# A change to a kernel

A Trainium2 kernel in raw Bass. Each change is traced through the code before it is run; then its result is given, and at the end why.

## The inputs

From the reference program:

~~~python
kernel_name = 'mk_gnn_ffn_d1_gnn_r8_0d09bc'
_drawn_inputs = setup_inputs
def setup_inputs(seed: int=0):
    np.random.seed(seed)
    _w = jnp.asarray
    def _rec_inputs():
        import jax
        import jax.numpy as jnp
        _gk = jax.random.key(seed)
        x = -0.000125 + 0.9999 * jax.random.normal(jax.random.fold_in(_gk, 1), (8192, 512), jnp.float32)
        src = jax.random.randint(jax.random.fold_in(_gk, 2), (131072,), 0, 8192, jnp.int32)
        dst = jax.random.randint(jax.random.fold_in(_gk, 3), (131072,), 0, 8192, jnp.int32)
        _o = jnp.argsort(dst, stable=True)
        src = src[_o]
        dst = dst[_o]
        edge_weight = jax.random.uniform(jax.random.fold_in(_gk, 12), (131072,), jnp.float32, 0.0, 0.999998)
        return (x, src, dst, edge_weight)
    x, src, dst, edge_weight = _rec_inputs()
    def _L0_gnn_setup():
        import jax, jax.numpy as jnp
        import numpy as np
        N_NODES = 8192
        N_EDGES = 65536
        FEAT_DIM = 512
        EMBED_DIM = 512
        key = jax.random.key(seed)
        k1, k2, k3, k4, k5 = jax.random.split(key, 5)
        x = jax.random.normal(k1, (N_NODES, FEAT_DIM), dtype=jnp.float32)
        limit = float(np.sqrt(6.0 / (EMBED_DIM + FEAT_DIM)))
        weight = jax.random.uniform(k2, (EMBED_DIM, FEAT_DIM), dtype=jnp.float32, minval=-limit, maxval=limit)
        row = jax.random.randint(k3, (N_EDGES,), 0, N_NODES, dtype=jnp.int64)
        col = jax.random.randint(k4, (N_EDGES,), 0, N_NODES, dtype=jnp.int64)
        vals = jax.random.uniform(k5, (N_EDGES,), dtype=jnp.float32)
        return {'x': x, 'weight': weight, 'row': row, 'col': col, 'vals': vals}
    _L0_gnn_all = _L0_gnn_setup()
    _L0_gnn_in = {k: v for k, v in _L0_gnn_all.items() if k in ('weight',)}
    del _L0_gnn_all
    def _L0_ffn_setup():
        import jax, jax.numpy as jnp
        import numpy as np
        MARK_AX = 0
        OP_MUL = 1
        OPCODE_BASE = 2
        ALU_LO, ALU_HI = (64, 80)
        AX_CARRY_LO, AX_CARRY_HI = (96, 112)
        OUTPUT_LO, OUTPUT_HI = (128, 144)
        NIB_A, NIB_B, RESULT, OP_START = (0, 1, 2, 3)
        GE_DIM = 160
        N_POS = 8
        N_LAYERS = 7
        OPCODE = 27
        def _decode_nibble(x16):
            return jnp.argmax(x16 > 0.5, axis=-1).astype(x16.dtype)
        key = jax.random.key(seed)
        k1, k2, k3 = jax.random.split(key, 3)
        x_bd = jax.random.uniform(k1, (4, 1024, 512), dtype=jnp.float32)
        W = jax.random.normal(k2, (N_LAYERS, GE_DIM, GE_DIM), dtype=jnp.float32) * 0.05
        b = jax.random.normal(k3, (N_LAYERS, GE_DIM), dtype=jnp.float32) * 0.01
        return {'x_bd': x_bd, 'W': W, 'b': b}
    _L0_ffn_all = _L0_ffn_setup()
    _L0_ffn_in = {k: v for k, v in _L0_ffn_all.items() if k in ('W', 'b')}
    del _L0_ffn_all
    return {'x': x, 'src': src, 'dst': dst, 'edge_weight': edge_weight, 'L0_gnn_weight': _L0_gnn_in['weight'], 'L0_ffn_W': _L0_ffn_in['W'], 'L0_ffn_b': _L0_ffn_in['b']}
def setup_inputs(seed=0):
    import zlib
    import numpy as np
    out = dict(_drawn_inputs(seed))
    spreads = {}
    factors = {}
    for name, (base, spread) in spreads.items():
        noise = np.random.default_rng([zlib.crc32(name.encode()), seed]).standard_normal(out[name].shape)
        drawn = base * np.exp(spread * noise) if base else spread * noise
        out[name] = jnp.asarray(drawn.astype(out[name].dtype))
    for name, factor in factors.items():
        out[name] = (out[name] * factor).astype(out[name].dtype)
    return out
~~~

## The kernel

This version passes the check below. Parts that the changes do not touch are left out, as marked.

~~~python
from contextlib import ExitStack
import concourse.bass as bass
from concourse import mybir
F32 = mybir.dt.float32
I32 = mybir.dt.int32
I16 = mybir.dt.int16
U16 = mybir.dt.uint16
BF16 = mybir.dt.bfloat16
ALU = mybir.AluOpType
ACT = mybir.ActivationFunctionType
AX_X = mybir.AxisListType.X
def gnn_ffn(nc, x, src, dst, edge_weight, gnn_w, ffn_w, ffn_b, out):
    P = 128
    N, D = x.shape
    E = src.shape[0]
    T = N // P
    KD = D // P
    HALVES = 2
    NC = E // (P * HALVES)
    NS = NC + T - 1
    NSP = NC + T
    AHEAD = 8
    CH = HALVES * NC
    KEY = 13
    QB = (NC * P).bit_length() - 1
    RING = 8
    SR = 8
    AGG = 4
    BEHIND = 2
    TURN_SLOTS = 6
    FFN_AT = 16
    LOADS = 16
    LT = T // LOADS
    L, G = ffn_w.shape[0], ffn_w.shape[1]
    GH = G // 2
    GP = 96
    LH = L - 2
    NT = 4
    QUARTERS = 4
    QT = T // QUARTERS
    SLOTS = QT * P
    GROUPS = QT // NT
    NH = 8
    FIRST_PACK = 2
    GS = 216
    PASSES = -(-SLOTS // GS)
    MARK_AX, OP_MUL, OPVAL = 0, 1, 2 + 27
    IN_A, IN_B, IN_OP, RESULT = 0, 1, 3 + 27, 2
    NIB0, OUT0 = 64, 128
    EPS = 1e-5
    MAGIC = float(3 << 22)
    assert N == 1 << KEY and 1 << QB == NC * P and NC == D and T == 64
    def sort_slots():
        yield "pack", 0, 0
        for k in range(1, QB + 1):
            if k > 7:
                yield "turn", k, 0
                for _ in range(TURN_SLOTS):
                    yield "rest", k, 0
                yield "turned", k, 0
            yield "flip", k, 0
            for j in reversed(range(min(k, 7) if k <= 7 else 7, k) if k > 7 else range(k)):
                yield "keys", k, j
                yield "weights", k, j
            if 7 < k < QB:
                yield "turn", k, 1
                for _ in range(TURN_SLOTS):
                    yield "rest", k, 1
                yield "turned", k, 1
                for j in reversed(range(7)):
                    yield "keys", k, j
                    yield "weights", k, j
        yield "index", 0, 0
        yield "source", 0, 0
        for what in ("maxima", "counts", "rows"):
            yield what + " summed", 0, 0
            for _ in range(TURN_SLOTS):
                yield "rest", 0, 0
            yield what, 0, 0
    TURNS = 2 * (QB - 7) - 1
    assert sum(what == "turn" for what, _, _ in sort_slots()) == TURNS
    def tile_after_turn():
        at, tiles = -8.0, []
        for what, k, _ in sort_slots():
            at += {"pack": 2.0, "flip": 0.4, "keys": 1.1, "weights": 0.9, "turned": 4.0}.get(what, 0.0)
            if what == "turn":
                tiles.append(min(T - 1, max(0, int(at / 4.4))))
        return tiles
    TURN_TILE = tile_after_turn()
    ctx = ExitStack()
    with ctx:
        def sb(name, shape, dt=F32):
            return ctx.enter_context(nc.sbuf_tensor(name, shape, dt))
        def sem(name):
            return ctx.enter_context(nc.semaphore(name))
        h_dram = nc.dram_tensor("h_rows", [N, D], F32, kind="Internal").ap()
        x1 = sb("x1", [P, T, D])
        EARLY = 2 * LH * 2 * GP + 4 * GP + 4 * 2 * GS
        AT_S = RING * D
        AT_EARLY = AT_S + SR * P
        AT_IOTA = AT_EARLY + EARLY
        AT_DATA = AT_IOTA + N // 2
        AT_SORT = AT_DATA + HALVES * 3 * NC
        AT_TAB = AT_SORT + 3 * NC + NC // 2
        REGION = AT_TAB + NSP + (NC + T) // 2
        region = sb("region", [P, REGION])
        def carver(start, end):
            at = [start]
            def carve(n, dt=F32):
                at[0] += n
                assert at[0] <= end, (at[0], end)
                v = region[:, at[0] - n:at[0]]
                return v if dt == F32 else v.bitcast(dt)
            return carve
        carve = carver(0, AT_IOTA)
        w_load = carve(KD * D).rearrange("p (k f) -> p k f", k=KD)
        wT = carve(KD * D).rearrange("p (k f) -> p k f", k=KD)
        xT = carve(2 * D).rearrange("p (s k n) -> p s k n", s=2, k=KD)
        h_out = carve(4 * D).rearrange("p (s f) -> p s f", s=4)
        junk = carve(D).bitcast(BF16).rearrange("p (s f) -> p s f", s=2)
        gathered = region[:, 0:AT_S].rearrange("p (s f) -> p s f", s=RING)
        spread = region[:, AT_S:AT_EARLY].rearrange("p (s n) -> p s n", s=SR)
        carve = carver(AT_EARLY, AT_IOTA)
        all_fwT = carve(2 * LH * 2 * GP)[0:GP, :]
        fwT = all_fwT.rearrange("p (h l e) -> p h l e", h=2, l=LH)
        all_fw_in = carve(4 * GP)[0:GP, :]
        fw_in = all_fw_in.rearrange("p (s e) -> p s e", s=2)
        act_f = carve(4 * 2 * GS)[0:GP, :].rearrange("p (b h n) -> p b h n", b=2, h=2)
        fw_load = act_f.rearrange("p b h n -> p (b h n)")[0:GH, 0:2 * LH * G].rearrange("p (h l d) -> p h l d", h=2, l=LH)
        iota_n = region[:, AT_IOTA:AT_DATA].bitcast(I16)
        carve = carver(AT_DATA, AT_SORT)
        dst_i = [carve(NC, I32) for _ in range(HALVES)]
        src_f = [carve(NC) for _ in range(HALVES)]
        weight = [carve(NC) for _ in range(HALVES)]
        carve = carver(AT_SORT, AT_TAB)
        keys = [carve(NC), carve(NC)]
        rest = carve(NC + NC // 2)
        swaps = [rest[:, i * NC // 2:(i + 1) * NC // 2].bitcast(I32) for i in range(2)]
# ... lines 139 to 166 left out
        carve = carver(AT_IOTA, AT_DATA)
        wide = max(SLOTS + P, PASSES * GS)
        both = carve(wide)
        packed = both[0:GP, :]
# ... lines 171 to 181 left out
        before = sb("before", [P, P])
# ... lines 183 to 204 left out
        psum = ctx.enter_context(nc.psum_tensor("psum", [P, 8 * D], F32))
        def bank(i, n=1):
            return psum[:, i * D:(i + n) * D]
        XT_BANK, LOW_BANK, COUNT_BANK, KEY_BANK, WEIGHT_BANK = 4, 4, 5, 6, 7
        s_w = sem("w_loaded")
        s_edge = [[sem(f"{what}_loaded{g}") for what in ("src", "dst", "weight")] for g in range(HALVES)]
        s_x = [sem(f"x_loaded{i}") for i in range(LOADS)]
        s_const = sem("constants")
        s_v = sem("vector_steps")
# ... lines 214 to 224 left out
        s_mean = sem("x_means_known")
        s_sd, s_rstd = sem("x_deviations"), sem("x_deviations_inverted")
        s_tr, s_tev, s_mm, s_hev = sem("x_transposed"), sem("xT_ready"), sem("multiplied"), sem("h_evacuated")
        s_hst = [sem(f"h_stored{u}") for u in range(4)]
# ... lines 229 to 262 left out
        def counters(eng, *names):
            found = [ctx.enter_context(eng.register(name)) for name in names]
            for register in found:
                eng.reg_mov(register, 0)
            return found
        def at_least(eng, semaphore, value):
            if not (isinstance(value, int) and value == 0):
                eng.wait_ge(semaphore, value)
        def row_of(g):
            return slice(32 * g, 32 * g + 1)
        def placed(eng, walk, g, i):
            first_t, last_t = max(0, i - NC + 1), min(T - 1, i)
            k = 2 * (i % AHEAD)
            return (eng.snap(walk[k], min_val=g * T + 1 + first_t, max_val=g * T + 1 + last_t),
                    eng.snap(walk[k + 1], min_val=g * NC + 1 + i - last_t, max_val=g * NC + 1 + i - first_t))
        SORT_STEPS = {"pack": 2, "flip": 1, "keys": 3, "weights": 3}
        def progress(turn):
            steps = turns = buffer = 0
            for what, _, _ in sort_slots():
                if what == "turn":
                    if turns == turn:
                        break
                    turns += 1
                steps += SORT_STEPS.get(what, 0)
                buffer ^= what == "weights"
            return steps, buffer
        def normalise(eng, h):
            t = slice(h * QT, (h + 1) * QT)
            def wide(a, n):
                return a[:, t].unsqueeze(2).to_broadcast([P, QT, n])
            eng.tensor_tensor(nib, x1[:, t, NIB0:NIB0 + 64], wide(all_mean, 64), ALU.subtract)
            eng.tensor_tensor(picks[:, :, 0:2], x1[:, t, MARK_AX:MARK_AX + 2], wide(all_mean, 2), ALU.subtract)
            eng.tensor_tensor(picks[:, :, 2:3], x1[:, t, OPVAL:OPVAL + 1], wide(all_mean, 1), ALU.subtract
                              ).then_inc(s_norm, 1)
            eng.wait_ge(s_norm, 2 * h + 1)
            eng.tensor_tensor(picks, picks, wide(all_rstd, 3), ALU.mult)
            eng.tensor_tensor(nib, nib, wide(all_rstd, 64), ALU.mult).then_inc(s_norm, 1)
        @block.sync
        def _(sp):
            def load_edges(g):
                for to, given, done_by in zip((src_f[g].bitcast(I32), dst_i[g], weight[g]), (src, dst, edge_weight), s_edge[g]):
                    sp.dma_start(to, given.rearrange("(g p t) -> g p t", g=HALVES, p=P)[g]).then_inc(done_by, 16)
            def load_x(i):
                n = T // LOADS
                sp.dma_start(x1[:, i * n:(i + 1) * n, :],
                             x[i * n * P:(i + 1) * n * P, :].rearrange("(t p) f -> p t f", p=P)).then_inc(s_x[i], 16)
            load_edges(0)
            sp.dma_start(w_load, gnn_w.rearrange("(k p) f -> p k f", p=P)).then_inc(s_w, 16)
            for i in range(LOADS):
                load_x(i)
            load_edges(1)
# ... lines 314 to 316 left out
            def load_ffn():
                sp.wait_ge(s_fz, 4)
                for h in range(2):
                    sp.dma_start(fw_load[:, h, :, :], ffn_w[1:L - 1, h * GH:(h + 1) * GH, :].rearrange("l e d -> e l d")
                                 ).then_inc(s_fw, 16)
                with nc.allow_non_contiguous_dma(reason="columns of the first layer, and the biases: a few hundred words"):
                    for r, s, c in ((0, 0, IN_A), (2, 0, IN_B), (4, 0, IN_OP), (1, 1, IN_A), (3, 1, IN_B), (4, 1, IN_OP)):
                        for h in range(2):
# ... lines 325 to 333 left out
            def landed(c):
                sp.wait_ge(s_gat[c % RING], 16 * (c // RING + 1))
                sp.sem_inc(s_landed, 1)
            def free(c):
                g, i = divmod(c, NC)
                if i == 0:
                    sp.wait_ge(s_tab, g + 1)
                if i % AHEAD == 0:
                    sp.reg_load(ends, chunk_end[row_of(g), i:i + AHEAD])
                sp.wait_ge(s_done, ends[i % AHEAD])
                sp.sem_inc(s_free, 1)
# ... lines 345 to 352 left out
            def store_hots(h):
                for k in range(h * (QT // NH), (h + 1) * (QT // NH)):
                    t = slice(k * NH, (k + 1) * NH)
                    sp.wait_ge(s_hot, k + 1)
                    sp.dma_start(out_v[:, t, 0:late], x1[:, t, 0:late]).then_inc(s_out, 16)
# ... lines 358 to 366 left out
        def _(pool):
# ... lines 368 to 382 left out
            for c in range(CH):
# ... lines 384 to 388 left out
                pool.indirect_dma_start(
                    gathered[:, (c + 1) % RING, :], None, h_dram,
                    bass.IndirectOffsetOnAxis(ap=dst_i[g][:, i:i + 1], axis=0),
                ).then_inc(s_gat[c % RING], 16)
# ... lines 393 to 400 left out
        def _(act):
# ... lines 402 to 404 left out
            def row_sum(a, func, bias, into):
                if sums[0] > 1:
                    act.wait_ge(s_sum, sums[0] - 1)
                act.activation(junk[:, sums[0] % 2, :], a, func, bias=bias, accum_out=into).then_inc(s_sum, 1)
                sums[0] += 1
            for k in range(KD):
                row_sum(w_load[:, k, :], ACT.Copy, 0.0, w_sum[:, k:k + 1])
            act.wait_ge(s_sum, sums[0])
            act.activation(w_sum[:, KD:2 * KD], w_sum[:, 0:KD], ACT.Copy, scale=-1.0 / D).then_inc(s_wmean, 1)
            act.wait_ge(s_wmean, 1)
            for k in range(KD):
                act.activation(w_load[:, k, :], w_load[:, k, :], ACT.Identity, bias=w_sum[:, KD + k:KD + k + 1]
                               ).then_inc(s_wc, 1)
            def x_sums(n):
                act.wait_ge(s_x[n // LT], 16)
                row_sum(x1[:, n, :], ACT.Copy, 0.0, x_sum[:, n:n + 1])
            def x_means(b):
                act.wait_ge(s_sum, sums[0])
                act.activation(x_neg[:, b * LT:(b + 1) * LT], x_sum[:, b * LT:(b + 1) * LT], ACT.Copy, scale=-1.0 / D
                               ).then_inc(s_mean, 1)
                act.wait_ge(s_mean, b + 1)
            def x_squares(n):
                row_sum(x1[:, n, :], ACT.Square, x_neg[:, n:n + 1], x_sq[:, n:n + 1])
            def x_deviations(b):
                act.wait_ge(s_sum, sums[0])
                act.activation(x_sd[:, b * LT:(b + 1) * LT], x_sq[:, b * LT:(b + 1) * LT], ACT.Sqrt, bias=eps[:, 0:1],
                               scale=1.0 / D).then_inc(s_sd, 1)
            def w_out(k):
                act.wait_ge(s_wtr, k + 1)
                act.activation(wT[:, k, :], bank(k), ACT.Copy).then_inc(s_wev, 1)
            def xT_out(n):
                act.wait_ge(s_tr, n + 1)
                if n >= 2:
                    act.wait_ge(s_mm, n - 1)
                act.activation(xT[:, n % 2, :, :].rearrange("p k n -> p (k n)"), bank(XT_BANK + n % 2), ACT.Copy
                               ).then_inc(s_tev, 1)
            def h_rows_out(n):
                act.wait_ge(s_mm, n + 1)
                if n % LT == 0:
                    act.wait_ge(s_rstd, n // LT + 1)
                if n >= 4:
                    act.wait_ge(s_hst[n % 4], 16 * (n // 4))
                act.activation(h_out[:, n % 4, :], bank(n % 4), ACT.Copy, scale=x_rstd[:, n:n + 1]).then_inc(s_hev, 1)
            def turn_out(turn):
                buffer = progress(turn)[1]
                act.wait_ge(s_turn_k[0], turn + 1)
                act.activation(keys[buffer], bank(KEY_BANK), ACT.Copy).then_inc(s_key_in[0], 1)
                act.wait_ge(s_turn_w[0], turn + 1)
                act.activation(weight[0], bank(WEIGHT_BANK), ACT.Copy).then_inc(s_wgt_in[0], 1)
            act.wait_ge(s_v, 1)
            for n in range(LT):
                x_sums(n)
            for k in range(KD):
                w_out(k)
            x_means(0)
            for n in range(LT):
                x_squares(n)
            x_deviations(0)
            for n in range(LT, 2 * LT):
                x_sums(n)
            x_means(1)
            for n in range(T):
                xT_out(n)
                if n:
                    h_rows_out(n - 1)
                    for turn in range(TURNS):
                        if TURN_TILE[turn] == n - 1:
                            turn_out(turn)
                if n + LT < T:
                    x_squares(n + LT)
                if n + 2 * LT < T:
                    x_sums(n + 2 * LT)
                if n % LT == LT - 1:
                    if n + LT < T:
                        x_deviations(n // LT + 1)
                    if n + 2 * LT < T:
                        x_means(n // LT + 2)
            h_rows_out(T - 1)
            for turn in range(TURNS):
                if TURN_TILE[turn] == T - 1:
                    turn_out(turn)
            def seed(u):
                if u >= AGG:
                    act.wait_ge(s_agg, u - AGG + 1)
                act.activation(bank((u + 1) % AGG), x1[:, u % T, :], ACT.Copy).then_inc(s_seed, 1)
            ends = counters(act, *[f"tile_end{k}" for k in range(AHEAD)])
            act.wait_ge(s_hev, T)
            for u in range(AGG):
                seed(u)
            for u in range(HALVES * T):
                g, n = divmod(u, T)
                if n == 0:
                    act.wait_ge(s_tab, g + 1)
                if n % AHEAD == 0:
                    act.reg_load(ends, tile_end[row_of(g), n:n + AHEAD])
                act.wait_ge(s_const, 7)
                act.wait_ge(s_done, ends[n % AHEAD])
                if g < HALVES - 1:
                    act.activation(x1[:, n, :], bank((u + 1) % AGG), ACT.Copy).then_inc(s_agg, 1)
                else:
                    act.activation(x1[:, n, :], bank((u + 1) % AGG), ACT.Copy, accum_out=all_sum[:, n:n + 1]).then_inc(s_agg, 1)
                if u + AGG < HALVES * T:
                    seed(u + AGG)
                if g == HALVES - 1:
                    act.wait_ge(s_agg, u + 1)
                    if n:
                        act.wait_ge(s_ev, 2 * n)
                    act.activation(neg_mean[:, :], all_sum[:, n:n + 1], ACT.Copy, scale=-1.0 / D).then_inc(s_ev, 1)
                    act.wait_ge(s_ev, 2 * n + 1)
                    act.activation(bank(LOW_BANK), x1[:, n, :], ACT.Square, bias=neg_mean[:, 0:1],
                                   accum_out=all_sq[:, n:n + 1]).then_inc(s_ev, 1)
            act.wait_ge(s_ev, 2 * T)
            go, = counters(act, "act_live")
            act.activation(all_sd[:, :], all_sq[:, :], ACT.Sqrt, bias=eps[:, 0:1], scale=1.0 / D).then_inc(s_alldev, 1)
            act.wait_ge(s_fwt, 1)
            for l in range(LH):
                for h in range(2):
                    last = act.activation(fwT[0:GH, h, l, :].rearrange("p (s e) -> p s e", s=2)[:, :, 0:GH],
                                          psum[0:GH, l * D + h * G:l * D + (h + 1) * G].rearrange("p (s e) -> p s e", s=2),
                                          ACT.Copy)
                last.then_inc(s_fwe, 1)
            act.wait_ge(s_fb, 16 * 5)
            base = [ctx.enter_context(act.register(f"abase{i}")) for i in range(NT)]
            layers, single = counters(act, "layers_wanted", "act_alone")
            def pack_tiles(h, g):
                act.wait_ge(s_place, h + 1)
                act.reg_load(base, starts[0:1, h, g * NT:(g + 1) * NT])
                act.wait_ge(s_pk, h * GROUPS + g + 1)
                for i in range(NT):
                    b = act.snap(base[i], min_val=0, max_val=SLOTS)
                    at_least(act, s_pke, h * QT + g * NT + i)
                    act.activation(packed[0:5, bass.ds(b, P)], bank(5 + 2 * (g % 2))[0:5, i * P:(i + 1) * P], ACT.Copy
                                   ).then_inc(s_pke, 1)
            def layers_of_pass(between):
                for l in range(L - 1):
                    act.reg_add(layers, layers, 1)
                    for e in range(2):
                        act.wait_ge(s_fs[e], layers)
                        act.activation(act_f[:, l % 2, e, :], bank(2 * (l % 2) + e)[0:GP, 0:2 * GS], ACT.Relu,
                                       bias=bias[:, e, l:l + 1]).then_inc(s_fa[e], 1)
                    if l in between:
                        with act.If_ne(single, 0):
                            pack_tiles(*between[l])
# ... lines 548 to 563 left out
        def _(dve):
            steps = [0]
            def step(ins):
                steps[0] += 1
                ins.then_inc(s_v, 1)
                dve.wait_ge(s_v, steps[0])
            step(dve.memset(eps[:, :], EPS))
            dve.wait_ge(s_const, 2)
            dve.tensor_copy(part_f[:, :], part_i[:, :])
            step(dve.tensor_scalar(odd_i[:, :], part_i[:, :], 1, None, ALU.bitwise_and))
            step(dve.tensor_scalar(odd_sign[:, 1:2], odd_i[:, :], 2.0, -1.0, ALU.mult, ALU.add))
            step(dve.tensor_scalar(odd_sign[:, 0:1], odd_sign[:, 1:2], -1.0, None, ALU.mult))
            def sort_edges(g):
                done = turns = now = half = 0
                def pairs(a, j):
                    v = a.rearrange("p (b s d) -> p b s d", s=2, d=1 << (j if j < 7 else j - 7))
                    return v[:, :, 0, :], v[:, :, 1, :]
                def single(a, j):
                    return a.rearrange("p (b d) -> p b d", d=1 << (j if j < 7 else j - 7))
                for what, k, j in sort_slots():
                    if what == "pack":
                        dve.wait_ge(s_edge[g][0], 16)
                        dve.tensor_scalar(keys[1].bitcast(I32), src_f[g].bitcast(I32), KEY, 0x3C000000,
                                          ALU.logical_shift_left, ALU.bitwise_or).then_inc(s_sort[g], 1)
                        dve.wait_ge(s_edge[g][1], 16)
                        dve.wait_ge(s_sort[g], 1)
                        dve.tensor_tensor(keys[0].bitcast(I32), keys[1].bitcast(I32), dst_i[g], ALU.bitwise_or
                                          ).then_inc(s_sort[g], 1)
                        dve.wait_ge(s_edge[g][2], 16)
                        done += 2
                    elif what == "flip":
                        a = keys[now]
                        dve.wait_ge(s_sort[g], done)
                        if k == 1:
                            v = a.rearrange("p (b q) -> p b q", q=4)[:, :, 2:4]
                            dve.tensor_scalar(v, v, -1.0, None, ALU.mult).then_inc(s_sort[g], 1)
                        elif k < 7:
                            u = 1 << (k - 1)
                            v = a.rearrange("p (b q) -> p b q", q=4 * u)[:, :, u:3 * u]
                            dve.tensor_scalar(v, v, -1.0, None, ALU.mult).then_inc(s_sort[g], 1)
                        elif k == 7:
                            v = a.rearrange("p (b s q) -> p b s q", s=2, q=64)
                            dve.tensor_scalar(v[:, :, 0, :], v[:, :, 0, :], odd_sign[:, 0:1], None, ALU.mult)
                            dve.tensor_scalar(v[:, :, 1, :], v[:, :, 1, :], odd_sign[:, 1:2], None, ALU.mult
                                              ).then_inc(s_sort[g], 1)
                        else:
                            u = 1 << (k - 8)
                            v = a.rearrange("p (b q) -> p b q", q=min(4 * u, NC))[:, :, u:min(3 * u, NC)]
                            dve.tensor_scalar(v, v, -1.0, None, ALU.mult).then_inc(s_sort[g], 1)
                        done += 1
                        dve.wait_ge(s_sort[g], done)
                    elif what == "keys":
                        low, high = pairs(keys[now], j)
                        to_low, to_high = pairs(keys[1 - now], j)
                        low_w, high_w = pairs(weight[g], j)
                        swap = single(swaps[half], j)
# ... lines 620 to 626 left out
                        dve.wait_ge(s_sort[g], done + 1)
                        dve.tensor_tensor(to_low, low, high, ALU.min).then_inc(s_sort[g], 1)
                        done += 3
                    elif what == "weights":
                        dve.wait_ge(s_sort[g], done - 1)
                        dve.copy_predicated(low_w, swap, high_w).then_inc(s_sort[g], 1)
                        dve.wait_ge(s_sort[g], done)
                        dve.tensor_tensor(to_high, low, high, ALU.max).then_inc(s_sort[g], 1)
                        dve.wait_ge(s_sort[g], done + 1)
                        dve.copy_predicated(high_w, swap, kept).then_inc(s_sort[g], 1)
                        done += 3
                        now = 1 - now
                        half = 1 - half
                    elif what == "turned":
                        turns += 1
                        if g == 0:
                            dve.wait_ge(s_key_in[g], turns)
                        else:
                            dve.wait_ge(s_turn_k[g], turns)
                            dve.tensor_copy(keys[now], bank(KEY_BANK)).then_inc(s_key_in[g], 1)
                            dve.wait_ge(s_turn_w[g], turns)
                            dve.tensor_copy(weight[g], bank(WEIGHT_BANK)).then_inc(s_wgt_in[g], 1)
                            dve.wait_ge(s_key_in[g], turns)
                    elif what == "index":
                        dve.wait_ge(s_sort[g], done)
                        dve.tensor_scalar(dst_i[g], keys[now].bitcast(I32), N - 1, None, ALU.bitwise_and
                                          ).then_inc(s_index, 1)
                    elif what == "source":
                        src_i = keys[1 - now].bitcast(I32)
                        step(dve.tensor_scalar(src_i, keys[now].bitcast(I32), KEY, N - 1,
                                               ALU.logical_shift_right, ALU.bitwise_and))
                        dve.tensor_copy(src_f[g], src_i).then_inc(s_fin[g], 1)
                    elif what == "maxima":
                        dve.wait_ge(s_stair[g], 1)
                        step(dve.tensor_reduce(top_f[:, :], bank(KEY_BANK).rearrange("p (b n) -> p b n", n=P), AX_X, ALU.max))
                        step(dve.tensor_scalar(top_i[:, :], top_f[:, :].bitcast(I32), KEY + 7, T - 1,
                                               ALU.logical_shift_right, ALU.bitwise_and))
                        step(dve.tensor_copy(top_f[:, :], top_i[:, :]))
                        dve.tensor_tensor(below.rearrange("p (b t) -> p b t", t=T),
                                          iota_p[:, 0:T].unsqueeze(1).to_broadcast([P, NC // P, T]),
                                          top_f[:, :].unsqueeze(2).to_broadcast([P, NC // P, T]), ALU.is_ge
                                          ).then_inc(s_fin[g], 1)
                    elif what == "counts":
                        dve.wait_ge(s_const, 7)
                        dve.wait_ge(s_stair[g], 2)
                        step(dve.tensor_scalar(m_col[:, :], bank(COUNT_BANK)[0:T, T:T + 1], float(NC - 1), None, ALU.min))
                        step(dve.tensor_tensor(last_col[:, :], m_col[:, :], part_f[0:T, :], ALU.add))
                        dve.scalar_tensor_tensor(tile_end[row_of(g), :], bank(COUNT_BANK)[row_of(g), 0:T], float(NC - 1),
                                                 iota_n[row_of(g), g * NS + 1:g * NS + 1 + T], ALU.min, ALU.add)
                        dve.tensor_scalar(over, iota_n[0:T, 0:NSP], last_col[:, 0:1], None, ALU.is_gt)
                        dve.tensor_scalar(keys[1 - now][0:T, :], iota_n[0:T, 0:NC], m_col[:, 0:1], None, ALU.is_ge
                                          ).then_inc(s_fin[g], 1)
                    elif what == "rows":
                        dve.wait_ge(s_stair[g], 3)
                        r = row_of(g)
                        to_1 = g * NC + 1
                        for cols, summed in ((slice(0, NC), bank(KEY_BANK)[r, :]), (slice(NC, NSP), bank(COUNT_BANK)[r, 0:T])):
                            dve.tensor_scalar(stair[r, cols, 0], summed, float(g * T + 1), None, ALU.add)
                            dve.scalar_tensor_tensor(stair[r, cols, 1], summed, -1.0,
                                                     iota_n[r, to_1 + cols.start:to_1 + cols.stop], ALU.mult, ALU.add)
                        dve.scalar_tensor_tensor(chunk_end[r, :], bank(WEIGHT_BANK)[r, :], float(g * NS + 1),
                                                 iota_n[r, 0:NC], ALU.add, ALU.add).then_inc(s_tab, 1)
                        dve.wait_ge(s_tab, g + 1)
                    yield what
            inverted = [0]
            def invert(b):
                dve.wait_ge(s_sd, b + 1)
                dve.reciprocal(x_rstd[:, b * LT:(b + 1) * LT], x_sd[:, b * LT:(b + 1) * LT]).then_inc(s_rstd, 1)
                inverted[0] += 1
            turns_seen = 0
            for what in sort_edges(0):
                if what == "turn":
                    while inverted[0] < LOADS and (inverted[0] * LT <= TURN_TILE[turns_seen] + 1):
                        invert(inverted[0])
                    turns_seen += 1
            while inverted[0] < LOADS:
                invert(inverted[0])
            walk = counters(dve, *[f"dve_stair{k}" for k in range(2 * AHEAD)])
            def build(g, i):
                if i % AHEAD == 0:
                    dve.reg_load(walk, stair[row_of(g), i:i + AHEAD, :].rearrange("p i w -> p (i w)"))
                tile, chunk = placed(dve, walk, g, i)
                slot = g * NS + i
                if slot >= SR:
                    dve.wait_ge(s_done, slot + 1 - SR)
                dve.scalar_tensor_tensor(spread[:, slot % SR, :], iota_n[:, bass.ds((tile - (g * T + 1)) * P, P)],
                                         src_f[g][:, bass.ds(chunk - (g * NC + 1), 1)],
                                         weight[g][:, bass.ds(chunk - (g * NC + 1), 1)].to_broadcast([P, P]),
                                         ALU.is_equal, ALU.mult).then_inc(s_op, 1)
            second = sort_edges(1)
            for i in range(NS):
                build(0, i)
                next(second, None)
                if i == SR:
                    for u in range(4):
                        dve.wait_ge(s_hst[u], 16 * (T // 4))
                    for cleared in (all_fwT, all_fw_in, bias.rearrange("p h l -> p (h l)"), fw_out[:, :]):
                        dve.memset(cleared, 0.0).then_inc(s_fz, 1)
            for _ in second:
                pass
            for i in range(NS):
                build(1, i)
            go, = counters(dve, "dve_live")
            dve.wait_ge(s_ev, 2 * T)
            for cleared in (packed, answer):
                dve.memset(cleared, 0.0)
            dve.memset(zero_row[:, :], 0.0)
            dve.memset(upto[:, :], 0.0).then_inc(s_rese, 1)
            dve.memset(ones_b[:, :], 1.0).then_inc(s_x1, 1)
            dve.wait_ge(s_x1, 1)
            seq = [0]
            def done(ins):
                seq[0] += 1
                ins.then_inc(s_seq, 1)
                dve.wait_ge(s_seq, seq[0])
            dve.wait_ge(s_alldev, 1)
            dve.tensor_scalar(all_mean[:, :], all_sum[:, :], 1.0 / D, None, ALU.mult)
            dve.reciprocal(all_rstd[:, :], all_sd[:, :]).then_inc(s_ev, 1)
            dve.wait_ge(s_ev, 2 * T + 1)
            dve.tensor_scalar(gain[:, :], all_rstd[:, :], 1.0, None, ALU.add).then_inc(s_gain, 1)
            dve.scalar_tensor_tensor(shift[:, :], all_mean[:, :], -1.0, all_rstd[:, :], ALU.mult, ALU.mult
                                     ).then_inc(s_gain, 1)
            dve.wait_ge(s_gain, 2)
            feature_steps, = counters(dve, "feature_steps_wanted")
            def again(ins):
                ins.then_inc(s_ln, 1)
                dve.reg_add(feature_steps, feature_steps, 1)
                dve.wait_ge(s_ln, feature_steps)
            def find_features(h):
                t = slice(h * QT, (h + 1) * QT)
                dve.wait_ge(s_norm, 2 * h + 2)
                dve.tensor_scalar(mark_axis, picks[:, :, 0:1], 0.5, None, ALU.is_ge)
                done(dve.scalar_tensor_tensor(nib, nib, 0.5, rev[:, :].unsqueeze(1).to_broadcast([P, QT, 64]),
                                              ALU.is_gt, ALU.mult))
                dve.scalar_tensor_tensor(marked[:, t].unsqueeze(2), picks[:, :, 1:2], 0.5, mark_axis, ALU.is_ge, ALU.mult)
                dve.tensor_copy(f_in[:, t, 4:5], picks[:, :, 2:3])
                done(dve.tensor_reduce(f_top, nib.rearrange("p t (g j) -> p t g j", g=4), AX_X, ALU.max))
                done(dve.tensor_scalar(f_val, f_top, -1.0, 16.0, ALU.mult, ALU.add))
                dve.scalar_tensor_tensor(f_in[:, t, 0:4], f_top, 0.0, f_val, ALU.is_gt, ALU.mult).then_inc(s_mark, 1)
                dve.wait_ge(s_mark, h + 1)
            def place_quarter(h):
                t = slice(h * QT, (h + 1) * QT)
                dve.wait_ge(s_rank2, h + 1)
                done(dve.scalar_tensor_tensor(place[:, t], bank(7)[:, 0:QT], 1.0, marked[:, t], ALU.add, ALU.mult))
                done(dve.tensor_scalar(place[:, t], place[:, t], -1.0, None, ALU.add))
                done(dve.tensor_tensor_scan(upto[:, 1:QT + 1], bank(7)[0:1, QT:2 * QT], zero_row[:, :], 0.0, ALU.add, ALU.add))
                done(dve.tensor_copy(starts[:, h, 0:QT + 1], upto[:, :]))
                done(dve.tensor_scalar(filled[:, :], upto[:, QT:QT + 1], 1.0 / GS, None, ALU.mult))
                dve.tensor_scalar(alone[:, h:h + 1], filled[:, :], 1.0, None, ALU.is_le)
                dve.tensor_scalar(active[:, h, :], iota_p[0:1, 0:PASSES], filled[:, 0:1], None, ALU.is_lt
                                  ).then_inc(s_place, 1)
                dve.wait_ge(s_place, h + 1)
            def slot_hots(h):
                at_least(dve, s_pk, h * GROUPS)
                for g in range(GROUPS):
                    t = slice(h * QT + g * NT, h * QT + (g + 1) * NT)
                    dve.tensor_tensor(slot_hot[:, g * NT:(g + 1) * NT, :],
                                      iota_p[:, :].unsqueeze(1).to_broadcast([P, NT, P]),
                                      place[:, t].unsqueeze(2).to_broadcast([P, NT, P]), ALU.is_equal
                                      ).then_inc(s_hotf, 1)
            pass_no, = counters(dve, "results_wanted")
            def answers(h):
                def one_pass(slots):
                    dve.reg_add(pass_no, pass_no, 1)
                    dve.wait_ge(s_res, pass_no)
                    again(dve.tensor_scalar(f_res[:, 0, :], bank(4)[0:1, 0:2 * GS], b_out[:, 0:1], MAGIC, ALU.add, ALU.add))
                    again(dve.tensor_scalar(f_res[:, 1, :], f_res[:, 0, :], MAGIC, 0.0, ALU.subtract, ALU.max))
                    again(dve.tensor_scalar(f_res[:, 0, :], f_res[:, 1, :], 15.0, None, ALU.min))
                    again(dve.scalar_tensor_tensor(answer[:, slots], f_res[:, 0, GS:2 * GS], 16.0,
                                                   f_res[:, 0, 0:GS], ALU.mult, ALU.add))
                    dve.memset(f_res[:, 1, 0:1], 0.0).then_inc(s_rese, 1)
# ... lines 798 to 805 left out
            def add_hots(h):
                for half in range(QT // NH):
# ... lines 808 to 818 left out
                    done(dve.tensor_copy(f_both_i[:, 0, :], f_both[:, :]))
                    dve.tensor_scalar(f_both_i[:, 1, :], f_both_i[:, 0, :], 15, None, ALU.bitwise_and)
                    dve.tensor_scalar(f_twice[:, :], marked[:, t], 2.0, None, ALU.mult)
                    done(dve.tensor_scalar(f_both_i[:, 2, :], f_both_i[:, 0, :], 4, None, ALU.arith_shift_right))
                    done(dve.tensor_copy(f_pair.rearrange("p t s -> p s t"), f_both_i[:, 1:3, :]))
                    done(dve.tensor_tensor(hot.rearrange("p t s j -> p (t s) j"),
# ... lines 825 to 849 left out
        def _(pe):
# ... lines 851 to 856 left out
            def turn_x(n):
                if n % LT == 0:
                    pe.wait_ge(s_x[n // LT], 16)
                if n >= 2:
                    pe.wait_ge(s_tev, n - 1)
                for k in range(KD):
                    last = pe.transpose(bank(XT_BANK + n % 2)[:, k * P:(k + 1) * P], x1[:, n, k * P:(k + 1) * P], ident[:, :])
                last.then_inc(s_tr, 1)
            def multiply(n):
                pe.wait_ge(s_tev, n + 1)
                if n < 4:
                    pe.wait_ge(s_wev, KD)
                else:
                    pe.wait_ge(s_hev, n - 3)
                for k in range(KD):
                    last = pe.matmul(bank(n % 4), xT[:, n % 2, k, :], wT[:, k, :], start=(k == 0), stop=(k == KD - 1))
                last.then_inc(s_mm, 1)
            def turn_edges(g, turn):
                steps, buffer = progress(turn)
                pe.wait_ge(s_sort[g], steps - 1)
                if turn or g:
                    pe.wait_ge(s_key_in[g if turn else g - 1], turn if turn else TURNS)
                for b in range(NC // P):
                    last = pe.transpose(bank(KEY_BANK)[:, b * P:(b + 1) * P], keys[buffer][:, b * P:(b + 1) * P], ident[:, :])
                last.then_inc(s_turn_k[g], 1)
                pe.wait_ge(s_sort[g], steps)
                if turn or g:
                    pe.wait_ge(s_wgt_in[g if turn else g - 1], turn if turn else TURNS)
                for b in range(NC // P):
                    last = pe.transpose(bank(WEIGHT_BANK)[:, b * P:(b + 1) * P], weight[g][:, b * P:(b + 1) * P], ident[:, :])
                last.then_inc(s_turn_w[g], 1)
            def turn_maxima(g):
                steps, buffer = progress(TURNS)
                pe.wait_ge(s_sort[g], steps)
                for b in range(NC // P):
                    last = pe.transpose(bank(KEY_BANK)[:, b * P:(b + 1) * P], keys[buffer][:, b * P:(b + 1) * P], ident[:, :])
                last.then_inc(s_stair[g], 1)
            def sum_counts(g):
                pe.wait_ge(s_fin[g], 2)
                blocks = NC // P
                for b in range(blocks):
                    pe.matmul(bank(COUNT_BANK)[0:T, 0:T], ones[:, 0:T], below[:, b * T:(b + 1) * T],
                              start=(b == 0), stop=(b == blocks - 1))
                for b in range(blocks):
                    last = pe.matmul(bank(COUNT_BANK)[0:T, T:T + 1], below[:, b * T:(b + 1) * T], ones[:, 0:1],
                                     start=(b == 0), stop=(b == blocks - 1))
                last.then_inc(s_stair[g], 1)
            def sum_rows(g):
                buffer = progress(TURNS)[1]
                pe.wait_ge(s_fin[g], 3)
                pe.matmul(bank(KEY_BANK)[0:T, :], ones[0:T, 0:T], over[:, 0:NC], start=True, stop=True)
                pe.matmul(bank(COUNT_BANK)[0:T, 0:T], ones[0:T, 0:T], over[:, NC:NSP], start=True, stop=True)
                pe.matmul(bank(WEIGHT_BANK)[0:T, :], ones[0:T - 1, 0:T], keys[1 - buffer][0:T - 1, :],
                          start=True, stop=True).then_inc(s_stair[g], 1)
            turn_x(0)
            for n in range(T):
                if n + 1 < T:
                    turn_x(n + 1)
                multiply(n)
                for turn in range(TURNS):
                    if TURN_TILE[turn] == n:
                        turn_edges(0, turn)
            turn_maxima(0)
            sum_counts(0)
            sum_rows(0)
            walk = counters(pe, *[f"pe_stair{k}" for k in range(2 * AHEAD)])
            def add_step(g, i):
                if i == 0:
                    pe.wait_ge(s_tab, g + 1)
                if i % AHEAD == 0:
                    pe.reg_load(walk, stair[row_of(g), i:i + AHEAD, :].rearrange("p i w -> p (i w)"))
                tile, chunk = placed(pe, walk, g, i)
                slot = g * NS + i
                pe.wait_ge(s_op, slot + 1)
                pe.wait_ge(s_landed, walk[2 * (i % AHEAD) + 1])
                pe.wait_ge(s_seed, walk[2 * (i % AHEAD)])
                pe.matmul(psum[:, bass.ds(tile % AGG * D, D)], spread[:, slot % SR, :],
                          region[:, bass.ds(chunk % RING * D, D)],
                          start=False, stop=True, skip_group_check=True).then_inc(s_done, 1)
            turns = 0
            second = sort_slots()
            for i in range(NS):
                add_step(0, i)
                what = next(second, ("", 0, 0))[0]
                if what == "turn":
                    turn_edges(1, turns)
                    turns += 1
# ... lines 944 to 947 left out
                elif what == "rows summed":
                    sum_rows(1)
            assert turns == TURNS and next(second, None) is None
            for i in range(NS):
                add_step(1, i)
# ... lines 953 to 966 left out
            def rank_quarter(h):
                t = slice(h * QT, (h + 1) * QT)
                pe.wait_ge(s_mark, h + 1)
                if h:
                    pe.wait_ge(s_place, h)
                pe.matmul(bank(7)[:, 0:QT], before[:, :], marked[:, t], start=True, stop=True)
                pe.matmul(bank(7)[:, QT:2 * QT], ones[:, :], marked[:, t], start=True, stop=True).then_inc(s_rank2, 1)
            def pack_tiles(h, g):
                k = h * GROUPS + g
                pe.wait_ge(s_hotf, k + 1)
                if k >= 2:
                    pe.wait_ge(s_pke, (k - 1) * NT)
                for i in range(NT):
                    last = pe.matmul(bank(5 + 2 * (g % 2))[0:5, i * P:(i + 1) * P], f_in[:, k * NT + i, :],
                                     slot_hot[:, g * NT + i, :], start=True, stop=True)
                last.then_inc(s_pk, 1)
            def spread_tiles(h, g):
                pe.wait_ge(s_quarter, h + 1)
                pe.reg_load(base, starts[0:1, h, g * NT:(g + 1) * NT])
                at_least(pe, s_spe, h * GROUPS + g)
                for i in range(NT):
                    b = pe.snap(base[i], min_val=0, max_val=SLOTS)
                    last = pe.matmul(bank(6)[:, i * P:(i + 1) * P], ones_b[:, :], answer[:, bass.ds(b, P)],
                                     start=True, stop=True)
                last.then_inc(s_sp, 1)
# ... lines 992 to 1026 left out
                def between(l):
                    if l == 0 and h + 1 < QUARTERS:
                        rank_quarter(h + 1)
                    if h and 0 <= l - FIRST_PACK < GROUPS:
                        spread_tiles(h - 1, l - FIRST_PACK)
                    if h + 1 < QUARTERS and 0 <= l - FIRST_PACK < GROUPS:
                        with pe.If_ne(single, 0):
                            pack_tiles(h + 1, l - FIRST_PACK)
# ... lines 1035 to 1046 left out
_INS = ["x", "src", "dst", "edge_weight", "L0_gnn_weight", "L0_ffn_W", "L0_ffn_b"]
def kernel(**inputs):
# ... lines 1049 to 1054 left out
    for name in _INS:
        a = _np.ascontiguousarray(inputs[name])
        arrays[f"in_{name}"] = a
        args.append(nc.dram_tensor(f"in_{name}", a.shape, _mybir.dt.from_np(a.dtype), kind="ExternalInput").ap())
    args.append(nc.dram_tensor("out_0", inputs["x"].shape, _mybir.dt.float32, kind="ExternalOutput").ap())
# ... lines 1060 to 1063 left out
~~~

## The check

Each version is built for the chip and then run in the instruction-level simulator with its race detector on. The run must end, and the outputs must be finite and agree with the reference within bounds. A version can fail by a data race, a semaphore race, a deadlock, NaN or inf, wrong values, a read of memory that it has not written, or a refusal by the build. The simulator fills memory that was never written with NaN and refuses most reads of bytes that still belong to an earlier tile.

## Change 1, to the kernel above

~~~diff
--- before.py
+++ after.py
@@ -79,14 +79,23 @@
             yield what, 0, 0
     TURNS = 2 * (QB - 7) - 1
     assert sum(what == "turn" for what, _, _ in sort_slots()) == TURNS
-    def tile_after_turn():
-        at, tiles = -8.0, []
-        for what, k, _ in sort_slots():
-            at += {"pack": 2.0, "flip": 0.4, "keys": 1.1, "weights": 0.9, "turned": 4.0}.get(what, 0.0)
+    def plan():
+        pack, flip, key_step, weight_step, turn, turned, tile = 9.0, 0.4, 1.05, 1.0, 1.3, 2.7, 3.75
+        vector, tensor, n, behind, inverts, b = 3.0, 24.0, 0, [], [], 0
+        for what, _, _ in sort_slots():
+            vector += {"pack": pack, "flip": flip, "keys": key_step, "weights": weight_step}.get(what, 0.0)
             if what == "turn":
-                tiles.append(min(T - 1, max(0, int(at / 4.4))))
-        return tiles
-    TURN_TILE = tile_after_turn()
+                while n < T - 1 and tensor + tile / 2 < vector:
+                    tensor, n = tensor + tile, n + 1
+                behind.append(n)
+                vector = tensor = max(vector, tensor)
+                vector, tensor = vector + turned, tensor + turn
+            inverts.append(0)
+            while b < LOADS and vector > 24.0 + (b * LT + 2) * tile:
+                inverts[-1], b = inverts[-1] + 1, b + 1
+        inverts[-1] += LOADS - b
+        return behind, inverts
+    TURN_TILE, INVERTS = plan()
     ctx = ExitStack()
     with ctx:
         def sb(name, shape, dt=F32):
@@ -451,34 +460,36 @@
                 act.activation(keys[buffer], bank(KEY_BANK), ACT.Copy).then_inc(s_key_in[0], 1)
                 act.wait_ge(s_turn_w[0], turn + 1)
                 act.activation(weight[0], bank(WEIGHT_BANK), ACT.Copy).then_inc(s_wgt_in[0], 1)
+            def statistics():
+                for b in range(LOADS):
+                    for n in range(b * LT, (b + 1) * LT):
+                        x_sums(n)
+                        yield
+                    x_means(b)
+                    yield
+                    for n in range(b * LT, (b + 1) * LT):
+                        x_squares(n)
+                        yield
+                    x_deviations(b)
+                    yield
+            known = statistics()
+            def some_statistics(units):
+                for _ in range(units):
+                    next(known, None)
             act.wait_ge(s_v, 1)
-            for n in range(LT):
-                x_sums(n)
             for k in range(KD):
                 w_out(k)
-            x_means(0)
-            for n in range(LT):
-                x_squares(n)
-            x_deviations(0)
-            for n in range(LT, 2 * LT):
-                x_sums(n)
-            x_means(1)
+            some_statistics(LT)
+            xT_out(0)
+            some_statistics(LT + 2)
             for n in range(T):
-                xT_out(n)
                 if n:
+                    xT_out(n)
                     h_rows_out(n - 1)
                     for turn in range(TURNS):
                         if TURN_TILE[turn] == n - 1:
                             turn_out(turn)
-                if n + LT < T:
-                    x_squares(n + LT)
-                if n + 2 * LT < T:
-                    x_sums(n + 2 * LT)
-                if n % LT == LT - 1:
-                    if n + LT < T:
-                        x_deviations(n // LT + 1)
-                    if n + 2 * LT < T:
-                        x_means(n // LT + 2)
+                some_statistics(3)
             h_rows_out(T - 1)
             for turn in range(TURNS):
                 if TURN_TILE[turn] == T - 1:
@@ -693,14 +704,9 @@
                 dve.wait_ge(s_sd, b + 1)
                 dve.reciprocal(x_rstd[:, b * LT:(b + 1) * LT], x_sd[:, b * LT:(b + 1) * LT]).then_inc(s_rstd, 1)
                 inverted[0] += 1
-            turns_seen = 0
-            for what in sort_edges(0):
-                if what == "turn":
-                    while inverted[0] < LOADS and (inverted[0] * LT <= TURN_TILE[turns_seen] + 1):
-                        invert(inverted[0])
-                    turns_seen += 1
-            while inverted[0] < LOADS:
-                invert(inverted[0])
+            for what, ready in zip(sort_edges(0), INVERTS):
+                for _ in range(ready):
+                    invert(inverted[0])
             walk = counters(dve, *[f"dve_stair{k}" for k in range(2 * AHEAD)])
             def build(g, i):
                 if i % AHEAD == 0:
~~~

### Trace

1. The diff, hunk by hunk.
- Hunk 1: `tile_after_turn()` becomes `plan()`. It returns `TURN_TILE` (17 tile numbers, used by tensor and scalar engines) and a new list `INVERTS` (one count per sort slot, used by the vector engine). No memory is touched.
- Hunk 2, scalar engine: the x statistics become a generator `statistics()`, drawn with `some_statistics(units)`. `xT_out(0)` moves ahead of most of them. Touched: `junk`, `x_sum`, `x_neg`, `x_sq`, `x_sd`, `xT`, bank 4; semaphores `s_sum`, `s_mean`, `s_sd`, `s_tev`.
- Hunk 3, vector engine: `invert(b)` calls are placed by `zip(sort_edges(0), INVERTS)` instead of by a comparison with `TURN_TILE`. Touched: `x_sd`, `x_rstd`, `s_sd`, `s_rstd`.

2. Constants. N = 8192, D = 512, T = 64, KD = 4, NC = 512, QB = 16, TURNS = 17, LOADS = 16, LT = 4.

3. The `plan()` model before the first turn. `vector` starts at 3.0. "pack" adds 9.0, giving 12.0. For k = 1..7 the loop yields one flip and `range(k)` pairs of keys and weights: 7 flips add 2.8, and 1+2+...+7 = 28 pairs add 28 × 2.05 = 57.4. The sum is 72.2.
The invert rule is `vector > 24.0 + (b * LT + 2) * tile`, with tile = 3.75. The thresholds are 31.5, 46.5, 61.5, 76.5, ... At 72.2 three are passed, so b = 3: batches 0, 1 and 2 have been scheduled.

4. The first "turn", at k = 8. The loop `while n < T - 1 and tensor + tile / 2 < vector` starts with tensor = 24, n = 0. At n = 12, tensor = 69.0 and 70.875 < 72.2 holds, so n becomes 13 and tensor 72.75. Then 74.625 < 72.2 is false. `behind.append(13)`, so TURN_TILE[0] = 13.
`vector = tensor = max(72.2, 72.75)` = 72.75, then vector = 75.45 and tensor = 74.05. The invert test for b = 3 is 75.45 > 76.5, which is false. INVERTS at this slot is 0.

5. The slots between "turn" and "turned". Six "rest" slots and "turned" itself follow. None is a key of the dictionary `{"pack", "flip", "keys", "weights"}`, so `vector` stays at 75.45 and INVERTS is 0 for each. At the k = 8 flip vector is 75.85, still under 76.5. The first "keys" slot brings 76.9, so `invert(3)` comes only after that slot.

6. Scalar engine: what must hold before `turn_out(0)`? In the loop, `turn_out(turn)` runs when `TURN_TILE[turn] == n - 1`, so at n = 14, after `h_rows_out(13)`. Earlier, at n = 13, stands `h_rows_out(12)`. There `if n % LT == 0: act.wait_ge(s_rstd, n // LT + 1)` asks for s_rstd >= 12 // 4 + 1 = 4.
The only printed increment of `s_rstd` is the one in `invert`: `dve.reciprocal(...).then_inc(s_rstd, 1)`. Four increments need `invert(3)`.

7. Vector engine: can it reach `invert(3)`? After the k = 7 steps it has run `invert(0..2)`, s_rstd = 3. `sort_edges` has no action for "turn" or "rest". At "turned", turns = 1 and g == 0, so it runs `dve.wait_ge(s_key_in[g], turns)`, that is s_key_in[0] >= 1. The printed increment of `s_key_in[0]` in the first half is in `turn_out`: `act.activation(keys[buffer], bank(KEY_BANK), ACT.Copy).then_inc(s_key_in[0], 1)`. The other increment, under `else`, is for g = 1 and comes later on this same queue.
So the vector engine waits for `turn_out(0)`, which sits behind `h_rows_out(12)` on the scalar queue, which waits for `invert(3)`, which sits behind "turned" on the vector queue. That is a closed cycle.

8. Do left-out lines open it? The omitted lines 620 to 626 are inside the "keys" branch, after this wait in program order. The branches for "turned" and the placement of `invert` are printed whole. The Trainium skill's ScalarE and VectorE queues (PSUM page, engine versus sequencer instructions) are strict FIFO, so nothing behind either wait can run ahead of it.

9. How did the removed code avoid this? At "turn" it ran `while inverted[0] < LOADS and (inverted[0] * LT <= TURN_TILE[turns_seen] + 1)`. With tile 13 it would have inverted batches 0 to 3 (12 <= 14), before the "turned" wait. The new rule compares modelled time with 14 tiles' worth plus 24, and the model says batch 3 is not due, although tile 12 lies before the turn. The guarantee was removed together with that comparison.

10. Is the arrival at this point otherwise possible, so that the hang is the first failure? Statistics: four units, then `xT_out(0)`, then six units finish deviations(0), 10 units per batch. At n = 13 the scalar engine has drawn 10 + 3 × 13 = 49 units before `h_rows_out(12)`, so deviations(3) at unit 40 is issued and s_sd reaches 4. `invert(1)` and `invert(2)` need units 20 and 30, drawn in the iterations n = 3 and n = 6. `h_rows_out(4)` at n = 5 and `h_rows_out(8)` at n = 9 need s_rstd of 2 and 3, which are supplied. Everything before n = 13 flows.

11. `xT_out(0)` moved early: it waits s_tr >= 1, posted by `turn_x(0)`, which needs only s_x[0] at the top of the tensor queue's tile work. It reads bank 4, while `w_out` reads banks 0 to 3. `multiply(0)` waits s_tev >= 1 and s_wev >= KD. Ordered.

12. Statistics hazards. `row_sum` waits `s_sum` to `sums[0] - 1` before rewriting the alternate `junk` slot, `x_means` and `x_deviations` wait for all sums, and `x_means` waits `s_mean` before squares read `x_neg`. `x_sums` waits `s_x[n // LT]`. Each b writes its own columns. These hold on every schedule.

13. Tensor engine at the stall. `multiply(n)` waits s_hev >= n - 3. s_hev stops at 12 (tiles 0 to 11), so multiply(13) and `turn_edges(0, 0)` run, then multiply(15) runs and multiply(16) waits s_hev >= 13 for ever. The tensor engine joins the hang and does not free it.

14. Weighing. No race, uninitialised read or build limit appears in the changed lines ahead of this point. The cycle depends on constants alone, not on timing: TURN_TILE[0] = 13 while only three inverts precede the first "turned". The forecast is a deadlock between the scalar and vector engines in the first sort's first turn.

Verdict before the run: it deadlocks (chance of passing: 2 in 100).

### Result

The version deadlocked.

~~~text
DeadlockException: Deadlock detected!
simulate(): machine quiescent with 5 timeline(s) still parked — deadlock:
  Core 0: DVE waits for ACT, ACT waits for DVE.
  The program has branches, so an instruction said to be still to come may never run.
  Core 0: DVE is stuck at I-12528 (EventSemaphore, just before kernel.py:623): keys_turned0 (Sem131) is 0 and must be >= 1. ACT I-8911 (Activation, kernel.py:460) would add 1, but comes 11 instructions after I-8894, where ACT is stuck; 16 more instructions would add to it.
  Core 0: ACT is stuck at I-8894 (EventSemaphore, just before kernel.py:456): x_deviations_inverted (Sem148) is 3 and must be >= 4. DVE I-12539 (Reciprocal, kernel.py:705) would add 1, but comes 7 instructions after I-12528, where DVE is stuck; 12 more instructions would add to it.
  Core 0: PL is stuck at I-4491 (EventSemaphore, just before kernel.py:398): h_stored0 (Sem153) is 48 and must be >= 256. SP I-100 (DMACopy, kernel.py:325) would add 16, but SP is stuck at it; 12 more instructions would add to it.
  Core 0: PE is stuck at I-48828 (EventSemaphore, just before kernel.py:878): xT_ready (Sem150) is 14 and must be >= 15. ACT I-8906 (Activation, kernel.py:448) would add 1, but comes 8 instructions after I-8894, where ACT is stuck; 49 more instructions would add to it.
  Core 0: SP is stuck at I-100 (DMACopy, kernel.py:325): h_evacuated (Sem152) is 12 and must be >= 13. ACT I-8895 (Activation, kernel.py:456) would add 1, but comes 1 instruction after I-8894, where ACT is stuck; 51 more instructions would add to it.
~~~

## Trying a fix

Step 7 found this cycle: `keys_turned0` stays 0 on DVE while ACT sees `x_deviations_inverted` at 3, needing 4. The timed rule slips again at turn 3, tile 20: 106.45 misses 106.5, leaving five inverts of six. `plan()` must bound inverts by the turn's tile.

~~~diff
--- before.py
+++ after.py
@@ -92,5 +92,5 @@
                 vector, tensor = vector + turned, tensor + turn
             inverts.append(0)
-            while b < LOADS and vector > 24.0 + (b * LT + 2) * tile:
+            while b < LOADS and (behind and b * LT <= behind[-1] or vector > 24.0 + (b * LT + 2) * tile):
                 inverts[-1], b = inverts[-1] + 1, b + 1
         inverts[-1] += LOADS - b
~~~

At each "turn" slot every batch with a tile up to `behind[-1]` is now inverted before DVE waits at "turned". An early `invert(b)` could block in turn, but batch 3 needs ACT iteration 9 before tile 13, and batch 5 needs iteration 16 before tile 20. The timed inverts also precede their next turn's tile, and the last turns reach tile 63. The remaining risk is a fault hidden behind the deadlock. Chance of passing: 90 in 100.

The patched version passed the check.

By the code the batches now precede the waits, and the run ended without a hang; the patched version was not run on a chip. The patch cures the fault. By the arithmetic it moves two inverts, of batches 3 and 5, ahead of their turns, giving up only their modelled later places. No run tested batch 5 alone. Another place to mend is the old-style comparison in the vector engine's loop, at "turn".

## Why change 1 failed

The rule comes from the code: a queue must issue all that its partner needs before a reply ahead of its own wait for that reply. Modelled time cannot promise this; program order can. The removed `while` compared with `TURN_TILE` and protected these lines.

A chip would hang too: the waits are real and the queues are in order (not run).

The trace in hindsight. The forecast was right. Steps 4 to 7 decided it, and the message confirms them. Step 13 is false: "multiply(15) runs and multiply(16) waits s_hev >= 13 for ever". `s_tev` stops at 14, because `xT_out(13)` is the last to run, so the tensor engine stops in `multiply(14)` at `pe.wait_ge(s_tev, n + 1)`, 14 of 15, as the message prints. The conclusion that it cannot free the cycle stands. Step 8 is wrong to place the left-out lines 620 to 626 wholly after the "turned" wait: the "keys" branch also runs in the 28 slots of k = 1 to 7, before it. The result shows that they do not open the cycle. Steps 11 and 12, on hazards of the moved statistics, rest on the code; the hang settles them only up to the stall, and the patched version, which leaves those lines alone, ran through them.

To carry over. When a cost model replaces an explicit comparison in placing one engine's work between its waits, compute the placement at every handshake and check that everything the partner needs before its reply is issued ahead of the wait for that reply.
